# A change to a kernel

A Trainium2 kernel in raw Bass. Each change is traced through the code before it is run; then its result is given, and at the end why.

## The kernel

This version passes the check below. Parts that the changes do not touch are left out, as marked.

~~~python
import concourse.bass as bass
from concourse import mybir
from contextlib import ExitStack
P = 128
def bass_gnn_then_routed_ffn(
    nc: bass.Bass,
    x: bass.AP,
    src: bass.AP,
    dst: bass.AP,
    edge_weight: bass.AP,
    gnn_W1: bass.AP,
    gnn_b1: bass.AP,
# ... lines 13 to 16 left out
    ffn_Wg: bass.AP,
    ffn_bg: bass.AP,
    ffn_Wd: bass.AP,
# ... lines 20 to 26 stand in the diff
    HID = ffn_W1.shape[1]
    NX = ffn_Wg.shape[1]
    KC = C // P
    KH = HID // P
    T = 4
    GE = T * P
    W = 96
    SLOTS = 8
    HALF = SLOTS // 2
    ITERS = -(-E // (GE * SLOTS))
    NG = ITERS * SLOTS
    NH = NG // HALF
    NB = -(-N // P)
    LAST = N - (NB - 1) * P
    NPAD = NB * P
    LEAD = 2
    DEPTH = 5
    AGG = NPAD + W
    GCH = -(-NG // P)
    TBL = NG + 8
    FULL_ROWS = E // GE
    LAST_EDGES = E - FULL_ROWS * GE
    BODY = (GCH - 1) * P
    TAILG = NG - BODY
    NT = NB + NX - 1
    QB = 4
    RING = 2 * QB
    LB = 7
    PAY = HID + C
    FAR = float(NT * P)
    PG = P + NX
    PERB = 512 // PG
    FUSED = 2 * PERB
# ... lines 60 to 76 stand in the diff
            return ctx.enter_context(nc.sbuf_tensor(name, shape, dt))
        def ps(name, shape):
            return ctx.enter_context(nc.psum_tensor(name, shape, f32))
        def sem(name):
            return ctx.enter_context(nc.semaphore(name))
        aggT = sb("aggT", [P, KC, AGG])
# ... lines 83 to 89 stand in the diff
        cur = sb("cur", [P, T])
        woff = sb("woff", [P, KWIN + 1])
        regs = sb("regs", [1, NH, 4], i32)
        wins = sb("wins", [1, NG, 2], i32)
        wg1 = sb("wg1", [P, KC, C])
        wg2 = sb("wg2", [P, KC, C])
        w1 = sb("w1", [P, KC, HID])
        identg = sb("identg", [P, KH, PG])
        b1col = sb("b1col", [P, KH])
        brow = sb("brow", [P, 2 * C + NX])
        zb = sb("zb", [P, C])
        ident = sb("ident", [P, P])
# ... lines 102 to 108 stand in the diff
        rstd = sb("rstd", [P, LNB, T])
        nmr = sb("nmr", [P, LNB, T])
        zeros = sb("zeros", [P, KC, P])
# ... lines 112 to 115 left out
        HT = work[:, 0:HID].rearrange("p (k n) -> p k n", k=KH)
        hid = work[:, HID:2 * HID].rearrange("p (k n) -> p k n", k=KH)
        payh = work[:, 2 * HID:3 * HID]
        w0 = 3 * HID
        xnT = work[:, w0:w0 + C].rearrange("p (k n) -> p k n", k=KC)
        xn2, x1, xb = (work[:, w0 + C * n:w0 + C * (n + 1)] for n in (1, 2, 3))
        hout = payh[:, 0:C]
        bstat = sb("bstat", [P, 6])
        bmv = sb("bmv", [P, 2])
        bstd = sb("bstd", [P, 2])
        lgpart = sb("lgpart", [P, 2, NX])
# ... lines 127 to 138 stand in the diff
            v = flat[:, n * RW:(n + 1) * RW]
            return (v if dt is f32 else v.bitcast(dt)).rearrange("p (c e) -> p c e", c=GCH)
        rdst_i, rsrc_i, rwgt, rdst, rsrc, rrel = table(0, i32), table(1, i32), table(2), table(3), table(4), table(5)
        def gvec(n, dt=f32):
            v = flat[:, 6 * RW + n * GCH:6 * RW + (n + 1) * GCH]
            return v if dt is f32 else v.bitcast(dt)
        def grow(n, dt=f32):
            v = work[0:1, n * GCH * P:(n + 1) * GCH * P]
# ... lines 147 to 157 left out
        payx = flat[:, o2 + QB * C:o2 + QB * C + QB * PAY].rearrange("p (b f) -> p b f", b=QB)
# ... lines 159 to 166 left out
        pA = ps("pA", [P, 2, 512])
# ... lines 168 to 171 left out
        pOV = pZ[:, C:C + KC * W]
        pROW = (pC[0:1, 0:NG], pC[0:1, 512:512 + NG], pT[0:1, 0:NG])
        pL = pT[:, 0:2 * NT]
        pF = pC[:, :].rearrange("p (b n) -> p b n", b=2)[:, :, 0:PERB * PG].rearrange("p b (c g) -> p b c g", g=PG)
        pLG = pA[:, 1, KC * W:KC * W + NX]
        block = ctx.enter_context(nc.Block())
# ... lines 178 to 184 stand in the diff
        s_tchain = sem("dve_table_step")
        s_float = sem("edge_rows_float")
        s_tT = sem("table_transposed")
# ... lines 188 to 192 left out
        s_xin = [sem(f"x_loaded_{i}") for i in range(SLOTS)]
        s_xst = [sem(f"xn_stored_{i}") for i in range(SLOTS)]
# ... lines 195 to 199 left out
        s_na = sem("normalised_by_act")
        s_np = sem("normalised_by_pool")
        s_aggclear = sem("aggT_cleared")
# ... lines 203 to 208 stand in the diff
        s_ovS = [sem(f"overflow_S_ready_{l}") for l in range(2)]
        s_ovmm = [sem(f"overflow_multiplied_{l}") for l in range(2)]
        s_ovadd = [sem(f"overflow_added_{l}") for l in range(2)]
        s_ovc = [sem(f"overflow_window_moved_{l}") for l in range(2)]
        s_stage = [sem(f"block_staged_{l}") for l in range(2)]
        s_z = [sem(f"Z_ready_{l}") for l in range(2)]
        s_zexp = [sem(f"Z_exp_ready_{l}") for l in range(2)]
# ... lines 216 to 222 stand in the diff
        s_xb = sem("x_block_loaded")
        s_tick = sem("dve_tick_step")
# ... lines 225 to 233 left out
        s_lgp = sem("logits_parts_ready")
        s_lg = sem("logits_copied")
# ... lines 236 to 242 stand in the diff
        s_oh = sem("choice_ready")
        s_rank = sem("ranks_ready")
# ... lines 245 to 260 left out
        def need(eng, semaphore, value):
            if isinstance(value, int) and value < 1:
                return
            eng.wait_ge(semaphore, value)
        def hold(eng, semaphore, value):
            if isinstance(value, int) and value < 1:
                return
            eng.wait_ge(semaphore, value)
            if not isinstance(value, int):
                eng.sem_inc(s_held[eng.engine], 1)
        class Steps:
            def __init__(self, eng, semaphore):
                self.eng, self.sem, self.base, self.n = eng, semaphore, 0, 0
            def then(self, ins, own=False):
                self.n += 1
                ins.then_inc(self.sem, 1)
                (hold if own else need)(self.eng, self.sem, self.base + self.n)
# ... lines 278 to 285 left out
        def block_of(j):
            return bass.ds(j * -P + (NB - 1) * P, P)
        def flows(k, j):
            return not isinstance(j, int) or j - k < NB
        def half_flags(eng, h):
            v = eng.value_load(regs[0:1, bass.ds(h, 1), 0], min_val=0, max_val=(1 << 17) - 1)
            return v >> 16, (v >> 8) & 255, v & 255
        def overflow_windows(eng, g):
            ws = eng.value_load(wins[0:1, bass.ds(g, 1), 0], min_val=0, max_val=NG * P)
            we = eng.value_load(wins[0:1, bass.ds(g, 1), 1], min_val=0, max_val=NG * P)
            return ws, we
        def ticks(eng, start, end, tick):
            with eng.If(start < end):
# ... lines 299 to 304 stand in the diff
                return x[bass.ds(c * (T * P), T * P), :].rearrange("(t p) f -> p t f", p=P)
            def xn_chunk(c):
                return xn_d[bass.ds(c * (T * P), T * P), :].rearrange("(t p) f -> p t f", p=P)
            AHEAD = SLOTS - 2
            for c in range(2):
                sp.dma_start(rows[:, c, :, :], x_chunk(c)).then_inc(s_xin[c], 16)
            sp.wait_ge(s_rows_clear, 3)
            for to, frm in ((rdst_i, dst), (rsrc_i, src), (rwgt, edge_weight)):
                sp.dma_start(to[:, 0:GCH - 1, :],
                             frm[0:BODY * GE].rearrange("(c p e) -> p c e", p=P, e=GE)).then_inc(s_rows, 16)
                sp.dma_start(to[0:FULL_ROWS - BODY, GCH - 1, :],
                             frm[BODY * GE:FULL_ROWS * GE].rearrange("(p e) -> p e", e=GE)).then_inc(s_rows, 16)
                sp.dma_start(to[FULL_ROWS - BODY:FULL_ROWS - BODY + 1, GCH - 1, 0:LAST_EDGES],
                             frm[FULL_ROWS * GE:E].rearrange("(a e) -> a e", a=1)).then_inc(s_rows, 16)
            for c in range(2, AHEAD):
                sp.dma_start(rows[:, c, :, :], x_chunk(c)).then_inc(s_xin[c], 16)
            for i in runs(sp, LNI):
                for s in range(SLOTS):
                    c = SLOTS * i + s
                    to = (s + AHEAD) % SLOTS
                    if not isinstance(i, int) or c + AHEAD <= LNC:
                        need(sp, s_xst[to], 16 * (i + 1 if s >= 2 else i))
                        if isinstance(i, int) and c + AHEAD == LNC:
                            sp.dma_start(rows[:, to, 0, :], x[LNC * T * P:(NB - 1) * P, :]).then_inc(s_xin[to], 16)
                            sp.dma_start(rows[0:LAST, to, 1, :], x[(NB - 1) * P:N, :]).then_inc(s_xin[to], 16)
                        else:
                            sp.dma_start(rows[:, to, :, :], x_chunk(c + AHEAD)).then_inc(s_xin[to], 16)
# ... lines 332 to 334 left out
                    sp.dma_start(xn_chunk(c), rows[:, s, :, :]).then_inc(s_xst[s], 16)
            sp.wait_ge(s_nd, LNC + 1)
            sp.wait_ge(s_na, LNC + 1)
            sp.dma_start(xn_d[LNC * T * P:(NB - 1) * P, :], rows[:, 0, 0, :]).then_inc(s_xst[0], 16)
            sp.dma_start(xn_d[(NB - 1) * P:N, :], rows[0:LAST, 0, 1, :]).then_inc(s_xst[0], 16)
            for to, frm in ((wg1, gnn_W1), (wg2, gnn_W2), (w1, ffn_W1),
                            (identg[:, :, P:PG], ffn_Wg)):
                sp.dma_start(to[:, :, :], frm.rearrange("(k p) n -> p k n", p=P)).then_inc(s_w, 16)
            for at, frm in ((0, gnn_b1), (C, gnn_b2), (2 * C, ffn_bg)):
                n = frm.shape[0]
                sp.dma_start(brow[:, at:at + n], frm.rearrange("(a n) -> a n", a=1).to_broadcast([P, n]))\
# ... lines 346 to 388 stand in the diff
                             ffn_Wd[:, k * P:(k + 1) * P, :].rearrange("x p c -> p x c")).then_inc(s_wd, 16)
            sp.dma_start(bd, ffn_bd.rearrange("x (a c) -> a (x c)", a=1).to_broadcast([P, NX * C])).then_inc(s_wd, 16)
            sp.wait_ge(s_out[0], 16 * (NT // QB + 1))
            for q in range(1, QB):
                sp.wait_ge(s_out[q], 16 * (NT // QB))
        @block.gpsimd
        def _(pool):
            pool.memset(rdst_i[0:TAILG, GCH - 1, :], N - 1).then_inc(s_rows_clear, 1)
            pool.memset(rsrc_i[0:TAILG, GCH - 1, :], 0).then_inc(s_rows_clear, 1)
            pool.memset(rwgt[0:TAILG, GCH - 1, :], 0.0).then_inc(s_rows_clear, 1)
            pool.memset(ones[:, :], 1.0).then_inc(s_const, 1)
            pool.wait_ge(s_const, 1)
            pool.affine_select(out=ident[:, :], in_=ones[:, :], compare_op=ALU.is_equal, fill=0.0, base=0,
                               pattern=[[-1, P]], channel_multiplier=1).then_inc(s_const, 1)
            pool.affine_select(out=flip[:, :], in_=ones[:, :], compare_op=ALU.is_equal, fill=0.0, base=-(P - 1),
                               pattern=[[1, P]], channel_multiplier=1).then_inc(s_const, 1)
            pool.affine_select(out=before[:, :], in_=ones[:, :], compare_op=ALU.is_gt, fill=0.0, base=0,
# ... lines 406 to 414 stand in the diff
            for i in runs(pool, LNI):
                for s in range(SLOTS):
                    c = SLOTS * i + s
                    hold(pool, s_nmr, c + 1)
# ... lines 419 to 437 stand in the diff
                                .then_inc(s_gath[layer][s], 16)
            for i in runs(pool, NB // (2 * LB)):
                for n in range(2):
                    c = 2 * i + n
                    hold(pool, s_lmm, c - 1)
                    hold(pool, s_in, c + 1)
# ... lines 444 to 451 stand in the diff
                                        bass.IndirectOffsetOnAxis(ids[:, r:r + 1], 0)).then_inc(s_pg[q], 16)
            def scatter(t, q, r):
                hold(pool, s_o, t + 3)
                pool.indirect_dma_start(out, bass.IndirectOffsetOnAxis(ids[:, r:r + 1], 0), obuf[:, q, :],
                                        None, bounds_check=N - 1, oob_is_err=False).then_inc(s_out[q], 16)
            for q in range(QB):
                gather(q, q, q)
            for i in runs(pool, NT // RING):
# ... lines 460 to 466 left out
        def _(act):
            def copy_table(n):
# ... lines 469 to 471 left out
                at = NG - c * P - cnt
# ... lines 473 to 475 left out
            def root(c, par, n):
                act.wait_ge(s_var, c + 1)
                act.activation(std[:, par, 0:n], mv[:, par, 0:n, 1], ACT.Sqrt, bias=epsc[:, :]).then_inc(s_std, 1)
            def normalise(c, slot, par, n):
                act.wait_ge(s_nmr, c + 1)
                for t in range(1, max(n - 1, 2)):
                    last = act.activation(rows[:, slot, t, :], rows[:, slot, t, :], ACT.Identity,
                                          bias=nmr[:, par, t:t + 1], scale=rstd[:, par, t:t + 1])
                last.then_inc(s_na, 1)
            for i in runs(act, LNI):
# ... lines 486 to 491 stand in the diff
                        normalise(c - 1, (s - 1) % SLOTS, (s - 1) % LNB, T)
            root(LNC, 0, LTAIL)
            normalise(LNC - 1, SLOTS - 1, LNB - 1, T)
            normalise(LNC, 0, 0, LTAIL)
            act.wait_ge(s_tcopied, 3 * GCH)
            act.wait_ge(s_const, NCONST)
            act.wait_ge(s_grow, 1)
            act.activation(aggT[:, 1, :], zeros[:, 0, 0:1].to_broadcast([P, AGG]), ACT.Copy).then_inc(s_aggclear, 1)
# ... lines 500 to 505 left out
            def exponent(layer, j):
                act.wait_ge(s_zb[layer], j + 2)
                act.wait_ge(s_elu[layer], j + 1)
# ... lines 509 to 511 left out
            def tick1(j, h):
                if flows(0, j):
                    stage_block(0, j, h)
                exponent(0, j)
# ... lines 516 to 521 stand in the diff
                if flows(1, j):
                    exponent(1, j)
                if flows(2, j):
                    act.wait_ge(s_var2, j + 1)
# ... lines 526 to 532 stand in the diff
                if flows(4, j):
# ... lines 534 to 547 stand in the diff
                tick2(j, None)
            act.wait_ge(s_dlog, 1)
# ... lines 550 to 561 left out
        def _(dve):
# ... lines 563 to 565 left out
            dve.wait_ge(s_const, 3)
            v.tensor_copy(identg[:, :, 0:P], ident[:, :].unsqueeze(1).to_broadcast([P, KH, P])).then_inc(s_const, 1)
            def tables():
                dve.wait_ge(s_rows, 9 * 16)
                parts = ((P, slice(0, GCH - 1)), (TAILG, slice(GCH - 1, GCH)))
                for n, c in parts:
                    v.tensor_copy(rsrc[0:n, c, :], rsrc_i[0:n, c, :]).then_inc(s_float, 1)
                    tc.then(v.tensor_copy(rdst[0:n, c, :], rdst_i[0:n, c, :]))
                LO, HI, D, Q = gvec(0), gvec(1), gvec(2), gvec(3)
                Di, Qi, NVi = gvec(5, i32), gvec(6, i32), gvec(7, i32)
                tc.then(v.memset(flat[:, 6 * RW:6 * RW + 2 * GCH], 0.0))
# ... lines 577 to 582 stand in the diff
                     .then_inc(s_float, 1)
                assert W == 96
# ... lines 585 to 593 left out
            def statistics(c, slot, par, n):
                for t in range(n):
                    last = v.bn_stats(stats[:, par, t, :], rows[:, slot, t, :])
                lnc.then(last, own=True)
                for t in range(n):
                    last = v.bn_aggr(mv[:, par, t, :], stats[:, par, t, :])
                last.then_inc(s_var, 1)
            def scales(c, slot, par, n):
                dve.wait_ge(s_std, c + 1)
                lnc.then(v.reciprocal(rstd[:, par, 0:n], std[:, par, 0:n]))
                v.scalar_tensor_tensor(out=nmr[:, par, 0:n], in0=mv[:, par, 0:n, 0], scalar=-1.0,
                                       in1=rstd[:, par, 0:n], op0=ALU.mult, op1=ALU.mult).then_inc(s_nmr, 1)
# ... lines 606 to 621 left out
            dve.wait_ge(s_xin[0], 16 * (LNI + 2))
            dve.wait_ge(s_na, LNC - (LNB - 1))
            dve.wait_ge(s_np, LNC - (LNB - 1))
            statistics(LNC, 0, 0, LTAIL)
            scales(LNC - 1, SLOTS - 1, LNB - 1, T)
            scales(LNC, 0, 0, LTAIL)
            def stage_idx(layer, h, half):
                v.tensor_copy(idx[:, half, :, :], tsrc[:, :, bass.ds(h * HALF, HALF)].rearrange("p t g -> p g t"))\
                 .then_inc(s_idx[layer], 1)
            dve.wait_ge(s_tcopied, 3 * GCH)
# ... lines 632 to 637 stand in the diff
            tc.then(v.tensor_copy(LOr[:, 0:NG], pROW[0]))
            tc.then(v.tensor_copy(HIr[:, 0:NG], pROW[1]))
            tc.then(v.tensor_copy(NVf[:, 0:NG], pROW[2]))
            tc.then(v.tensor_tensor_scan(INC[:, 0:NG], NVf[:, 0:NG], NVf[:, 0:NG], 0.0, ALU.add, ALU.bypass))
            tc.then(v.tensor_tensor(STA[:, 0:NG], INC[:, 0:NG], NVf[:, 0:NG], ALU.subtract))
            for r, frm in ((0, STA), (1, INC)):
                tc.then(v.tensor_copy(wins[0:1, :, r], frm[:, 0:NG]))
            LO4 = LOr[:, 0:NG].rearrange("o (h g) -> o h g", g=HALF)
# ... lines 646 to 675 left out
            for sm in (s_zb[0], s_zb[1], s_xn2, s_hb, s_elu[0], s_elu[1], s_var2, s_xTc, s_lg):
                dve.sem_inc(sm, 1)
            dve.sem_inc(s_o, 2)
            dve.wait_ge(s_const, NCONST)
            dve.wait_ge(s_tcopied, 3 * GCH)
# ... lines 681 to 683 left out
            def build_S(layer, g, half):
                dve.wait_ge(s_mm[layer], g + (SLOTS - 1))
                for t in range(T):
                    last = v.tensor_scalar(S[:, half, t, :], iota_w[:, :], tdst[:, t, bass.ds(g, 1)],
                                           twgt[:, t, bass.ds(g, 1)], ALU.is_equal, ALU.mult)
                last.then_inc(s_S[layer], 1)
            def overflow(layer, g, base):
                ws, we = overflow_windows(dve, g)
                with dve.If(ws < we):
                    with dve.Fori(ws, we) as w:
                        k = within(w - ws + 1, 1, KWIN)
                        v.tensor_scalar(cur[:, :], tdst[:, :, bass.ds(g, 1)].rearrange("p t g -> p (t g)"),
                                        woff[:, bass.ds(k, 1)], None, ALU.subtract).then_inc(s_ovc[layer], 1)
                        dve.wait_ge(s_ovc[layer], w + 1)
                        for t in range(T):
                            last = v.tensor_scalar(Sov[:, t, :], iota_w[:, :], cur[:, t:t + 1],
                                                   twgt[:, t, bass.ds(g, 1)], ALU.is_equal, ALU.mult)
                        last.then_inc(s_ovS[layer], 1)
                        dve.wait_ge(s_ovmm[layer], w + 1)
                        at = within(base + k * W, 0, N - 1)
# ... lines 704 to 707 left out
            def edges_half(layer, h, with_overflow):
                for u in range(HALF):
                    g = HALF * h + u
                    if u % 2 == 0:
                        pair = dve.value_load(regs[0:1, bass.ds(h, 1), 1 + u // 2], min_val=0,
                                              max_val=(1 << 2 * PACK) - 1)
                        bases = [nc.s_assert_within(one, 0, N - 1, skip_runtime_bounds_check_because=
                                                    "a dst is below the number of nodes")
                                 for one in (pair & ((1 << PACK) - 1), pair >> PACK)]
                    hold(dve, s_add[layer], g + 2)
                    if with_overflow:
                        overflow(layer, g, bases[u % 2])
                    dve.wait_ge(s_mm[layer], g + 1 + SLOTS)
                    to = aggT[:, :, bass.ds(bases[u % 2], W)]
                    v.tensor_tensor(to, to, pA[:, u % 2, 0:KC * W].rearrange("p (k n) -> p k n", k=KC), ALU.add)\
                     .then_inc(s_add[layer], 1)
                    build_S(layer, g + 2, u % 2)
            def z_biased(layer, j):
                dve.wait_ge(s_z[layer], j + 1)
                dve.wait_ge(s_zexp[layer], j + 1)
                dve.wait_ge(s_elu[layer], j + 1)
                v.tensor_tensor(zb[:, :], pZ[:, 0:C], brow[:, layer * C:(layer + 1) * C], ALU.add)\
                 .then_inc(s_zb[layer], 1)
            def elu(layer, j, to):
# ... lines 732 to 738 stand in the diff
            def tick1(j):
                z_biased(0, j)
                elu(0, j, hout).then_inc(s_elu[0], 1)
                if flows(0, j):
                    dve.wait_ge(s_blkclear, j + 1)
            bc = Steps(dve, s_tick)
            def tick2(j):
                bc.base, bc.n = 3 * j, 0
# ... lines 747 to 757 left out
                if flows(1, j):
                    bc.then(elu(1, j, zb[:, :]))
                if flows(2, j):
                    dve.wait_ge(s_std2, j + 2)
                    bc.then(v.reciprocal(bstd[:, 1:2], bstd[:, 0:1]))
                    dve.wait_ge(s_xT, j + 1)
# ... lines 764 to 770 stand in the diff
                    bc.then(v.bn_stats(bstat[:, :], x1), own=True)
                    v.bn_aggr(bmv[:, :], bstat[:, :]).then_inc(s_var2, 1)
                dve.wait_ge(s_payc, j + 2)
                hold(dve, s_log, j + 2)
# ... lines 775 to 778 left out
                v.tensor_tensor(LG[:, bass.ds(j * -1 + (NB - 1 + DEPTH), 1), :].rearrange("p b e -> p (b e)"), lgpart[:, 0, :],
                                lgpart[:, 1, :], ALU.add).then_inc(s_lg, 1)
            for layer in range(2):
                if layer:
# ... lines 783 to 789 stand in the diff
                for half in range(2):
                    build_S(layer, half, half)
                with dve.Fori(0, ITERS) as i:
                    for half in range(2):
                        h = 2 * i + half
                        ovf, start, end = half_flags(dve, h)
                        with dve.If(ovf > 0):
                            edges_half(layer, h, True)
# ... lines 798 to 806 left out
            dve.wait_ge(s_lg, NB + DEPTH + 1)
            dve.wait_ge(s_mm[1], NG + SLOTS)
            lg = LG[:, 0:NB, :]
            DL, EX, SC, OH, CNT, INC, PL = (gate(n) for n in range(7))
# ... lines 811 to 831 left out
            HB = NB // 2
# ... lines 833 to 835 left out
            for e in range(NX):
                last = v.tensor_tensor_scan(INC[:, :, e], CNT[:, :, e], CNT[:, :, e], 0.0, ALU.add, ALU.bypass)
            gc.then(last)
            gc.then(v.tensor_tensor(PL, INC, CNT, ALU.subtract))
            n_e, tiles, ends, starts, first = (zexp[:, 8 * n:8 * n + NX] for n in range(5))
# ... lines 841 to 850 left out
            for n in range(2):
                half = PL[:, n * HB:(n + 1) * HB, :]
# ... lines 853 to 898 left out
            def output(t, q):
                ec = dve.value_load(etab[0:1, bass.ds(t, 1)], min_val=0, max_val=(NX - 1) * C)
                dve.wait_ge(s_y, t + 3)
                v.tensor_tensor(obuf[:, q, :], pA[:, q % 2, 0:C], bd[:, bass.ds(ec, C)], ALU.add).then_inc(s_yb, 1)
                dve.wait_ge(s_yb, t + 1)
                v.scalar_tensor_tensor(out=obuf[:, q, :], in0=obuf[:, q, :], scalar=lists[:, 1, bass.ds(t, 1)],
                                       in1=payx[:, q, HID:PAY], op0=ALU.mult, op1=ALU.add).then_inc(s_o, 1)
# ... lines 906 to 914 left out
            dve.wait_ge(s_out[0], 16 * (NT // QB))
            output(NT - 1, 0)
        @block.tensor
        def _(pe):
            mm = nc.tensor.matmul
            for layer in range(2):
                pe.sem_inc(s_mm[layer], SLOTS)
            pe.wait_ge(s_const, 3)
            pe.wait_ge(s_gvec, 1)
            for c in range(GCH):
                cnt = P if c < GCH - 1 else TAILG
                at = NG - c * P - cnt
                for to, vector in zip(pROW, (gvec(0), gvec(1), gvec(3))):
                    last = mm(to[:, at:at + cnt], vector[0:cnt, c:c + 1], flip[0:cnt, P - cnt:P],
                              start=True, stop=True)
            last.then_inc(s_grow, 1)
            pe.wait_ge(s_float, 2 + GCH)
            pe.wait_ge(s_rows, 9 * 16)
            n = 0
            for rowtable in (rrel, rsrc, rwgt):
                for c in range(GCH):
                    cnt = P if c < GCH - 1 else TAILG
                    need(pe, s_tcopied, n - 1)
                    for t in range(T):
                        at = (n % 2) * 512 + t * P
                        last = mm(pB[:, at:at + cnt], rowtable[0:cnt, c, t * P:(t + 1) * P],
                                  flip[0:cnt, P - cnt:P], start=True, stop=True)
                    last.then_inc(s_tT, 1)
                    n += 1
            pe.wait_ge(s_tcopied, 3 * GCH)
            pe.wait_ge(s_regs, 1)
            pe.wait_ge(s_const, NCONST)
# ... lines 947 to 956 stand in the diff
                wg = (wg1, wg2)[layer]
                pe.wait_ge(s_stage[layer], j + 2)
                pe.wait_ge(s_zb[layer], j + 2)
                for k in range(KC):
                    last = mm(pZ[:, 0:C], stage[:, k, :], wg[:, k, :], start=(k == 0), stop=(k == KC - 1))
                last.then_inc(s_z[layer], 1)
            def tick1(j):
                z_part(0, j)
            def tick2(j):
                if flows(4, j - 1):
                    pe.wait_ge(s_gelu, j + 1)
                pe.wait_ge(s_payc, j + 1)
# ... lines 969 to 972 left out
                for m in range(FUSED, KH):
                    at = C + (m - FUSED) * P
                    last = nc.tensor.transpose(pT[:, at:at + P], HT[:, m, :], ident[:, :])
                last.then_inc(s_hback, 1)
                for m in range(FUSED, KH):
                    last = mm(pLG, HT[:, m, :], identg[:, m, P:PG], start=(m == FUSED), stop=(m == KH - 1))
                last.then_inc(s_log, 1)
                if flows(3, j):
                    pe.wait_ge(s_hb, j + 2)
                    for m in range(KH):
                        for k in range(KC):
                            last = mm(pB[:, m * P:(m + 1) * P], w1[:, k, m * P:(m + 1) * P], xnT[:, k, :],
                                      start=(k == 0), stop=(k == KC - 1))
                    last.then_inc(s_hT, 1)
                if flows(0, j):
                    z_part(1, j)
                if flows(2, j):
                    pe.wait_ge(s_xn2, j + 2)
                    pe.wait_ge(s_payc, j + 2)
                    for k in range(KC):
# ... lines 993 to 1022 stand in the diff
            pe.wait_ge(s_payc, NB + DEPTH + 1)
            pe.wait_ge(s_hb, NB + 5)
            HB = NB // 2
            for to, what in ((pB, before), (pC, ones)):
                for n in range(2):
                    last = mm(to[:, n * 512:n * 512 + HB * NX], what[:, :],
                              gate(3)[:, n * HB:(n + 1) * HB, :].rearrange("p b e -> p (b e)"), start=True, stop=True)
            last.then_inc(s_rank, 1)
            pe.wait_ge(s_xTc, NB + 3)
            for i in runs(pe, NB // (2 * LB)):
                for n in range(2):
                    pe.wait_ge(s_tile, 2 * i + n + 1)
                    pe.wait_ge(s_tgate, 2 * i + n + 1)
                    for k in range(LB):
                        outer = isinstance(i, int)
                        last = mm(pL, lane_is[:, n, k, :], tile_is[:, n, k, :, :].rearrange("p v n -> p (v n)"),
                                  start=(outer and i == 0 and n == 0 and k == 0),
                                  stop=(outer and i > 0 and n == 1 and k == LB - 1))
                    last.then_inc(s_lmm, 1)
            pe.wait_ge(s_wd, 16 * (KH + 1))
            pe.wait_ge(s_etr, 1)
            def transpose_tile(i, q):
                pe.wait_ge(s_pg[q], 16 * (i + 1))
                for m in range(KH):
                    last = nc.tensor.transpose((pB, pC)[q % 2][:, m * P:(m + 1) * P],
                                               payx[:, q, m * P:(m + 1) * P], ident[:, :])
                last.then_inc(s_eT, 1)
            def expert(t, q):
# ... lines 1051 to 1054 left out
                for m in range(KH):
                    last = mm(pA[:, q % 2, 0:C], HTx[:, q % 2, m, :], wdk[:, m, bass.ds(ec, C)],
                              start=(m == 0), stop=(m == KH - 1))
                last.then_inc(s_y, 1)
# ... lines 1059 to 1082 left out
~~~

## The check

Each version is built for the chip and then run in the instruction-level simulator with its race detector on. The run must end, and the outputs must be finite and agree with the reference within bounds. A version can fail by a data race, a semaphore race, a deadlock, NaN or inf, wrong values, a read of memory that it has not written, or a refusal by the build. The simulator fills memory that was never written with NaN and refuses most reads of bytes that still belong to an earlier tile.

## Change 1, to the kernel above

~~~diff
--- before.py
+++ after.py
@@ -20,7 +20,7 @@
     ffn_bd: bass.AP,
     out: bass.AP,
 ):
-    f32, i32 = mybir.dt.float32, mybir.dt.int32
+    f32, i32, i16, u8 = mybir.dt.float32, mybir.dt.int32, mybir.dt.int16, mybir.dt.uint8
     ALU, ACT, AX = mybir.AluOpType, mybir.ActivationFunctionType, mybir.AxisListType
     N, C = x.shape
     E = dst.shape[0]
@@ -60,17 +60,24 @@
     EPS = 1e-5
     PACK = 14
     KWIN = (N - 1) // W
+    XT = T - 1
+    XSP, XACT, XREGS = 88, 40, 32
+    XPAD = 2 * SLOTS
+    ROWB = 4 * C
     LNC = NB // T
     LNI = LNC // SLOTS
     LNB = 4
     LTAIL = NB - LNC * T
     assert NH - 1 + LEAD >= NB
+    assert N < (1 << 15) and XSP + XACT == P and FULL_ROWS >= NG - SLOTS and NG - SLOTS == BODY
     assert SLOTS == 2 * HALF and HALF == 4 and NB < 256 and NPAD < (1 << PACK)
     assert NB % (2 * LB) == 0 and C + (KH - FUSED) * P <= 512 and 0 < TAILG <= 32 and FULL_ROWS > BODY
     assert LNC == LNI * SLOTS and SLOTS % LNB == 0 and 3 * GCH <= LNC and LTAIL == 2 and NT % RING == 1 and NH < P
     xn_d = nc.dram_tensor("xn_scratch", [N, C], f32, kind="Internal").ap()
-    h1_d = nc.dram_tensor("h1_scratch", [NPAD, C], f32, kind="Internal").ap()
-    pay_d = nc.dram_tensor("pay_scratch", [NPAD, PAY], f32, kind="Internal").ap()
+    h1_d = nc.dram_tensor("h1_scratch", [NPAD + P, C], f32, kind="Internal").ap()
+    pay_d = nc.dram_tensor("pay_scratch", [NPAD + DEPTH * P, PAY], f32, kind="Internal").ap()
+    xp_d = nc.dram_tensor("x_padded", [NPAD, C], f32, kind="Internal").ap()
+    xoff_d = nc.dram_tensor("row_offsets", [XPAD + NG, P], i32, kind="Internal").ap()
     ctx = ExitStack()
     with ctx:
         def sb(name, shape, dt=f32):
@@ -83,7 +90,7 @@
         rows = sb("rows", [P, SLOTS, T, C])
         tdst = sb("tdst", [P, T, TBL])
         twgt = sb("twgt", [P, T, TBL])
-        tsrc = sb("tsrc", [P, T, TBL])
+        tsrc = sb("tsrc", [P, T, TBL], i16)
         idx = sb("idx", [P, 2, HALF, T], i32)
         S = sb("S", [P, 2, T, W])
         Sov = sb("Sov", [P, T, W])
@@ -102,7 +109,6 @@
         flip = sb("flip", [P, P])
         ones = sb("ones", [P, P])
         before = sb("before", [P, P])
-        iota_w = sb("iota_w", [P, W])
         stats = sb("stats", [P, LNB, T, 6])
         mv = sb("mv", [P, LNB, T, 2])
         std = sb("std", [P, LNB, T])
@@ -127,12 +133,14 @@
         LG = sb("LG", [P, NB + DEPTH, NX])
         epsc = sb("epsc", [P, 1])
         prefer = sb("prefer", [P, NX])
-        tnum = sb("tnum", [P, NT])
         iota_p = sb("iota_p", [P, P])
+        iota_w, tnum = iota_p[:, 0:W], iota_p[:, 0:NT]
         node = sb("node", [P, NB])
         lists = sb("lists", [P, 2, NT])
         ids = sb("ids", [P, RING], i32)
         etab = sb("etab", [1, NT], i32)
+        xrow = sb("xrow", [P, C])
+        xoff = [sb(f"xoff_{e}", [1, n], i32) for e, n in (("sp", XSP), ("act", XACT))]
         flat = aggT[:, :, :].rearrange("p k n -> p (k n)")
         RW = GCH * GE
         def table(n, dt=f32):
@@ -178,7 +186,7 @@
         s_held = {e.engine: sem(f"held_{n}") for n, e in
                   (("sync", nc.sync), ("pool", nc.gpsimd), ("dve", nc.vector), ("act", nc.scalar))}
         s_const = sem("constants_ready")
-        NCONST = 12
+        NCONST = 10
         s_rows_clear = sem("edge_rows_padded")
         s_rows = sem("edge_rows_loaded")
         s_w = sem("weights_loaded")
@@ -203,6 +211,11 @@
         s_blkclear = sem("aggT_block_cleared")
         s_idx = [sem(f"indices_staged_{l}") for l in range(2)]
         s_gath = [[sem(f"rows_gathered_{l}_{i}") for i in range(SLOTS)] for l in range(2)]
+        s_xoff = sem("row_offsets_ready")
+        s_xoffst = sem("row_offsets_stored")
+        s_xpad = sem("x_padded_stored")
+        s_ring = [[sem(f"row_offsets_loaded_{l}_{e}") for e in ("sp", "act")] for l in range(2)]
+        s_xrow = [[sem(f"single_rows_loaded_{l}_{e}") for e in ("sp", "act")] for l in range(2)]
         s_S = [sem(f"S_ready_{l}") for l in range(2)]
         s_mm = [sem(f"group_multiplied_{l}") for l in range(2)]
         s_add = [sem(f"group_added_{l}") for l in range(2)]
@@ -216,7 +229,6 @@
         s_zb = [sem(f"Z_biased_{l}") for l in range(2)]
         s_zneg = [sem(f"Z_negative_part_{l}") for l in range(2)]
         s_elu = [sem(f"elu_ready_{l}") for l in range(2)]
-        s_free = [sem(f"elu_store_done_{l}") for l in range(2)]
         s_eln = [sem(f"elu_step_{l}") for l in range(2)]
         s_h1st = sem("h1_stored")
         s_x1st = sem("x1_stored")
@@ -236,7 +248,6 @@
         s_hback = sem("hidden_transposed_back")
         s_payc = sem("hidden_rows_copied")
         s_payst = sem("hidden_rows_stored")
-        s_payfree = sem("hidden_rows_store_done")
         s_gate = sem("dve_gate_step")
         s_dlog = sem("logits_less_max_ready")
         s_gexp = sem("gate_exp_ready")
@@ -299,6 +310,47 @@
                 with eng.Fori(start, end) as j:
                     tick(nc.s_assert_within(j, 0, NB - 1, skip_runtime_bounds_check_because=
                                             "the table's last end is the number of blocks"))
+        def pairs(eng, body):
+            with eng.Fori(0, ITERS // 2) as q:
+                for par in range(2):
+                    body(2 * q + par, par)
+            body(ITERS - 1, (ITERS - 1) % 2)
+        def source_stored(eng, layer):
+            if layer == 0:
+                eng.wait_ge(s_xst[0], 16 * (LNI + 2))
+                for s in range(1, SLOTS):
+                    eng.wait_ge(s_xst[s], 16 * LNI)
+            else:
+                eng.wait_ge(s_h1st, 16 * (NB + 2))
+        def row_buffer(par):
+            return xrow[:, :] if par else rows[:, SLOTS - 1, XT, :]
+        def load_offsets(eng, layer, who, i):
+            n, lane = (XSP, XACT)[who], (0, XSP)[who]
+            row = i * -SLOTS + (XPAD + NG - SLOTS)
+            eng.dma_start(xoff[who][:, :], xoff_d[bass.ds(row, 1), lane:lane + n]).then_inc(s_ring[layer][who], 16)
+        def single_rows(eng, layer, who, i, par, first, last):
+            n, lane = (XSP, XACT)[who], (0, XSP)[who]
+            source = (xn_d, h1_d)[layer].rearrange("n c -> (n c)").bitcast(u8)
+            to = row_buffer(par).bitcast(u8)
+            for at in range(first, last, XREGS):
+                upto = min(at + XREGS, last)
+                if at == 0:
+                    hold(eng, s_mm[layer], SLOTS * i + 1)
+                    hold(eng, s_ring[layer][who], 16 * (i + 1))
+                _, values = nc.values_load_multi_w_load_instructions(
+                    xoff[who][0:1, at:upto], engines=[eng.engine], min_val=0, max_val=(N - 1) * ROWB,
+                    skip_runtime_bounds_check_because="a src is a node's number")
+                if at == 0:
+                    hold(eng, s_xrow[layer][who], 16 * (i * n + 1))
+                if upto == n:
+                    load_offsets(eng, layer, who, i + 1)
+                for k, v in enumerate(values, lane + at):
+                    eng.dma_start(to[k:k + 1, :], source[bass.ds(v, ROWB)].rearrange("(a n) -> a n", a=1))\
+                       .then_inc(s_xrow[layer][who], 16)
+        def start_rows(eng, layer, who):
+            eng.sem_inc(s_xrow[layer][who], 16)
+            load_offsets(eng, layer, who, 0)
+            source_stored(eng, layer)
         @block.sync
         def _(sp):
             def x_chunk(c):
@@ -346,43 +398,12 @@
                   .then_inc(s_w, 16)
             with nc.allow_non_contiguous_dma(reason="1024 bias values, once"):
                 sp.dma_start(b1col[:, :], ffn_b1.rearrange("(k p) -> p k", p=P)).then_inc(s_w, 16)
-            sp.sem_inc(s_free[0], 1)
-            sp.wait_ge(s_elu[0], 2)
-            sp.sem_inc(s_free[0], 1)
-            with sp.Fori(0, NB) as b:
-                sp.wait_ge(s_elu[0], b + 3)
-                sp.dma_start(h1_d[block_of(b), :], hout).then_inc(s_h1st, 16)
-                sp.wait_ge(s_h1st, 16 * (b + 1))
-                sp.sem_inc(s_free[0], 1)
-            sp.sem_inc(s_free[1], 1)
-            sp.sem_inc(s_payfree, 1)
-            sp.wait_ge(s_elu[1], 1)
-            def load_x(j):
-                if isinstance(j, int) and j == 0:
-                    sp.dma_start(xb[0:LAST, :], x[(NB - 1) * P:N, :]).then_inc(s_xb, 16)
-                else:
-                    sp.dma_start(xb, x[block_of(j), :]).then_inc(s_xb, 16)
-            load_x(0)
-            def blocks_io(j, load=None, x1_rows=True, hidden_rows=True):
-                if x1_rows or load is not None:
-                    sp.wait_ge(s_elu[1], j + 2)
-                if load is not None:
-                    load()
-                if x1_rows:
-                    sp.dma_start(pay_d[block_of(j - 1), HID:PAY], x1).then_inc(s_x1st, 16)
-                    sp.wait_ge(s_x1st, 16 * j)
-                sp.sem_inc(s_free[1], 1)
-                sp.wait_ge(s_payc, j + 2)
-                if hidden_rows:
-                    sp.dma_start(pay_d[block_of(j - DEPTH), 0:HID], payh).then_inc(s_payst, 16)
-                    sp.wait_ge(s_payst, 16 * (j - DEPTH + 1))
-                sp.sem_inc(s_payfree, 1)
-            for j in range(DEPTH):
-                blocks_io(j, lambda: load_x(j), x1_rows=j > 0, hidden_rows=False)
-            with sp.Fori(DEPTH, NB) as j:
-                blocks_io(j, lambda: load_x(j))
-            for j in range(NB, NB + DEPTH):
-                blocks_io(j, x1_rows=j == NB)
+            sp.dma_start(xp_d[0:N, :], x[:, :]).then_inc(s_xpad, 16)
+            sp.dma_start(xp_d[N:NPAD, :], x[0:NPAD - N, :]).then_inc(s_xpad, 16)
+            sp.wait_ge(s_xoffst, 3 * 16)
+            for layer in range(2):
+                start_rows(sp, layer, 0)
+                pairs(sp, lambda i, par: single_rows(sp, layer, 0, i, par, 0, XSP))
             sp.wait_ge(s_stage[1], NB + 1)
             for k in range(KH):
                 sp.dma_start(wdk[:, k, :].rearrange("p (x c) -> p x c", x=NX),
@@ -406,9 +427,9 @@
                                pattern=[[1, P]], channel_multiplier=-1).then_inc(s_const, 1)
             for t in (tdst, twgt, tsrc):
                 pool.memset(t[:, :, NG:TBL], 0.0).then_inc(s_tbl_clear, 1)
-            for to, pattern, base, per_lane in ((iota_w, [[1, W]], 0, 0), (woff, [[W, KWIN + 1]], 0, 0),
+            for to, pattern, base, per_lane in ((woff, [[W, KWIN + 1]], 0, 0),
                                                 (prefer, [[-1, NX]], NX, 0), (iota_p, [[1, P]], 0, 0),
-                                                (tnum, [[1, NT]], 0, 0), (node, [[P, NB]], 0, 1)):
+                                                (node, [[P, NB]], 0, 1)):
                 pool.iota(to[:, :], pattern, base=base, channel_multiplier=per_lane,
                           allow_small_or_imprecise_dtypes=True).then_inc(s_const, 1)
             pool.memset(zeros[:, :, :], 0.0).then_inc(s_const, 1)
@@ -419,19 +440,14 @@
                     pool.tensor_scalar(rows[:, s, T - 1, :], rows[:, s, T - 1, :], mv[:, s % LNB, T - 1, 0:1],
                                        rstd[:, s % LNB, T - 1:T], ALU.subtract, ALU.mult).then_inc(s_np, 1)
             for layer, source in ((0, xn_d), (1, h1_d)):
-                if layer == 0:
-                    pool.wait_ge(s_xst[0], 16 * (LNI + 2))
-                    for s in range(1, SLOTS):
-                        pool.wait_ge(s_xst[s], 16 * LNI)
-                else:
-                    pool.wait_ge(s_h1st, 16 * NB)
+                source_stored(pool, layer)
                 with pool.Fori(0, ITERS) as i:
                     for s in range(SLOTS):
                         g = SLOTS * i + s
                         if s % HALF == 0:
                             hold(pool, s_idx[layer], 2 * i + s // HALF + 1)
                         hold(pool, s_mm[layer], g + 1)
-                        for t in range(T):
+                        for t in range(XT if s == SLOTS - 1 else T):
                             at = idx[:, s // HALF, s % HALF, t:t + 1]
                             pool.indirect_dma_start(rows[:, s, t, :], None, source,
                                                     bass.IndirectOffsetOnAxis(at, 0))\
@@ -444,8 +460,8 @@
                     pool.tensor_tensor(tile_is[:, n, :, 1, :], in_tile[:, n, :, :],
                                        per_node(4)[:, bass.ds(c * LB, LB)].unsqueeze(2).to_broadcast([P, LB, NT]),
                                        ALU.mult).then_inc(s_tgate, 1)
-            pool.wait_ge(s_payst, 16 * NB)
-            pool.wait_ge(s_x1st, 16 * NB)
+            pool.wait_ge(s_payst, 16 * (NB + DEPTH + 1))
+            pool.wait_ge(s_x1st, 16 * (NB + 2))
             def gather(t, q, r):
                 hold(pool, s_ids, t + 1)
                 pool.indirect_dma_start(payx[:, q, :], None, pay_d,
@@ -486,6 +502,14 @@
                 for s in range(SLOTS):
                     c = SLOTS * i + s
                     root(c, s % LNB, T)
+                    if isinstance(c, int) and c == LNC - SLOTS:
+                        act.wait_ge(s_xoff, 2)
+                        act.dma_start(xoff_d[XPAD:XPAD + BODY, :].rearrange("(c p) e -> p c e", p=P),
+                                      rsrc_i[:, 0:GCH - 1, XT * P:T * P]).then_inc(s_xoffst, 16)
+                        act.dma_start(xoff_d[XPAD + BODY:XPAD + NG, :],
+                                      rsrc_i[0:TAILG, GCH - 1, XT * P:T * P]).then_inc(s_xoffst, 16)
+                        act.wait_ge(s_const, NCONST)
+                        act.dma_start(xoff_d[0:XPAD, :].bitcast(f32), zeros[0:XPAD, 0, :]).then_inc(s_xoffst, 16)
                     if isinstance(c, int) and c >= LNC - 3 * GCH:
                         copy_table(c - (LNC - 3 * GCH))
                     if not (isinstance(c, int) and c == 0):
@@ -516,6 +540,8 @@
                 if flows(0, j):
                     hold(act, s_stage[0], j + 2)
                     act.activation(aggT[:, :, block_of(j)], zeros[:, :, :], ACT.Copy).then_inc(s_blkclear, 1)
+                act.wait_ge(s_elu[0], j + 2)
+                act.dma_start(h1_d[block_of(j - 1), :], hout).then_inc(s_h1st, 16)
             def tick2(j, h):
                 if flows(0, j):
                     stage_block(1, j, h)
@@ -526,7 +552,7 @@
                     act.wait_ge(s_xn2, j + 1)
                     act.activation(bstd[:, 0:1], bmv[:, 1:2], ACT.Sqrt, bias=epsc[:, :]).then_inc(s_std2, 1)
                 act.wait_ge(s_hback, j + 2)
-                act.wait_ge(s_payfree, j + 1)
+                act.wait_ge(s_payst, 16 * (j + 1))
                 act.activation(payh[:, 0:FUSED * P].rearrange("p (b c n) -> p b c n", b=2, n=P), pF[:, :, :, 0:P],
                                ACT.Copy)
                 act.activation(payh[:, FUSED * P:], pT[:, C:C + (KH - FUSED) * P], ACT.Copy).then_inc(s_payc, 1)
@@ -534,14 +560,32 @@
                     act.wait_ge(s_hb, j + 2)
                     act.wait_ge(s_log, j + 2)
                     act.activation(HT, hid, ACT.Gelu).then_inc(s_gelu, 1)
+                act.wait_ge(s_payc, j + 2)
+                act.dma_start(pay_d[block_of(j - DEPTH), 0:HID], payh).then_inc(s_payst, 16)
+                if flows(1, j):
+                    act.wait_ge(s_elu[1], j + 2)
+                    act.dma_start(pay_d[block_of(j - 1), HID:PAY], x1).then_inc(s_x1st, 16)
+                if flows(0, j):
+                    act.dma_start(xb, xp_d[block_of(j), :]).then_inc(s_xb, 16)
             for sm in (s_stage[0], s_zexp[0], s_stage[1], s_zexp[1], s_std2, s_gelu, s_payc):
                 act.sem_inc(sm, 1)
+            for sm in (s_h1st, s_x1st, s_payst):
+                act.sem_inc(sm, 16)
+            def iteration(layer, i, par):
+                for half in range(2):
+                    if not isinstance(i, int):
+                        single_rows(act, layer, 1, i + 1, 1 - par, half * XACT // 2, (half + 1) * XACT // 2)
+                    h = 2 * i + half
+                    _, start, end = half_flags(act, h)
+                    ticks(act, start, end, lambda j: (tick1, tick2)[layer](j, h))
+            act.wait_ge(s_xoffst, 3 * 16)
+            act.wait_ge(s_xpad, 2 * 16)
             for layer in range(2):
-                with act.Fori(0, ITERS) as i:
-                    for half in range(2):
-                        h = 2 * i + half
-                        _, start, end = half_flags(act, h)
-                        ticks(act, start, end, lambda j: (tick1, tick2)[layer](j, h))
+                start_rows(act, layer, 1)
+                if layer:
+                    act.dma_start(xb, xp_d[block_of(0), :]).then_inc(s_xb, 16)
+                single_rows(act, layer, 1, 0, 0, 0, XACT)
+                pairs(act, lambda i, par: iteration(layer, i, par))
                 if layer == 0:
                     tick1(NB, None)
             for j in range(NB, NB + DEPTH):
@@ -577,6 +621,9 @@
                 for n, c in parts:
                     v.tensor_reduce(LO[0:n, c], rdst[0:n, c, :], axis=AX.X, op=ALU.min)
                     tc.then(v.tensor_reduce(HI[0:n, c], rdst[0:n, c, :], axis=AX.X, op=ALU.max))
+                for n, c in parts:
+                    mine = rsrc_i[0:n, c, XT * P:T * P]
+                    v.tensor_scalar(mine, mine, ROWB.bit_length() - 1, None, ALU.logical_shift_left).then_inc(s_xoff, 1)
                 for c in range(GCH):
                     n = P if c < GCH - 1 else TAILG
                     v.tensor_scalar(rrel[0:n, c, :], rdst[0:n, c, :], LO[0:n, c:c + 1], None, ALU.subtract)\
@@ -632,6 +679,7 @@
             for half in range(2):
                 stage_idx(0, half, half)
             dve.wait_ge(s_grow, 1)
+            dve.wait_ge(s_xoffst, 3 * 16)
             v.memset(aggT[:, 0, :], 0.0).then_inc(s_aggclear, 1)
             dve.wait_ge(s_grow, 1)
             LOr, HIr, NVf, INC, STA = grow(1, i32), grow(0), grow(2), grow(3), grow(4)
@@ -732,7 +780,7 @@
                 dve.wait_ge(s_zexp[layer], j + 2)
                 v.tensor_scalar(zexp[:, :], zexp[:, :], -1.0, None, ALU.add).then_inc(s_eln[layer], 1)
                 if layer == 0:
-                    dve.wait_ge(s_free[0], j + 1)
+                    dve.wait_ge(s_h1st, 16 * (j + 1))
                 dve.wait_ge(s_eln[layer], j + 1)
                 return v.scalar_tensor_tensor(out=to, in0=zb[:, :], scalar=0.0, in1=zexp[:, :],
                                               op0=ALU.max, op1=ALU.add)
@@ -764,7 +812,7 @@
                     v.tensor_scalar(xn2, x1, bmv[:, 0:1], bstd[:, 1:2], ALU.subtract, ALU.mult).then_inc(s_xn2, 1)
                 if flows(1, j):
                     dve.wait_ge(s_xb, 16 * (j + 1))
-                    dve.wait_ge(s_free[1], j + 1)
+                    dve.wait_ge(s_x1st, 16 * (j + 1))
                     dve.wait_ge(s_xn2, j + 2)
                     v.tensor_tensor(x1, zb[:, :], xb, ALU.add).then_inc(s_elu[1], 1)
                     dve.wait_ge(s_elu[1], j + 2)
@@ -783,7 +831,7 @@
                     dve.wait_ge(s_blkclear, NB)
                     dve.wait_ge(s_w, 8 * 16)
                     for s in range(SLOTS):
-                        dve.wait_ge(s_gath[0][s], 16 * T * ITERS)
+                        dve.wait_ge(s_gath[0][s], 16 * (T if s < SLOTS - 1 else XT) * ITERS)
                     for half in range(2):
                         stage_idx(layer, half, half)
                 dve.sem_inc(s_add[layer], 2)
@@ -947,10 +995,11 @@
             for sm in (s_xT, s_hT, s_z[0], s_z[1], s_log, s_hback):
                 pe.sem_inc(sm, 1)
             pe.sem_inc(s_y, 2)
-            def products(slot, Sx, to, semaphore):
+            def products(slot, par, Sx, to, semaphore):
                 for k in range(KC):
                     for t in range(T):
-                        last = mm(to[:, k * W:(k + 1) * W], rows[:, slot, t, k * P:(k + 1) * P], Sx[:, t, :],
+                        edge = row_buffer(par) if slot == SLOTS - 1 and t == XT else rows[:, slot, t, :]
+                        last = mm(to[:, k * W:(k + 1) * W], edge[:, k * P:(k + 1) * P], Sx[:, t, :],
                                   start=(t == 0), stop=(t == T - 1))
                 last.then_inc(semaphore, 1)
             def z_part(layer, j):
@@ -993,30 +1042,36 @@
                         last = nc.tensor.transpose(pT[:, k * P:(k + 1) * P], xn2[:, k * P:(k + 1) * P], ident[:, :])
                     last.then_inc(s_xT, 1)
                 pe.wait_ge(s_lg, j + 2)
-            def edges_half(layer, i, h, half, with_overflow):
+            def edges_half(layer, i, par, h, half, with_overflow):
                 for u in range(HALF):
                     s, g = half * HALF + u, HALF * h + u
-                    pe.wait_ge(s_gath[layer][s], 16 * T * (i + 1))
+                    if s == SLOTS - 1:
+                        pe.wait_ge(s_gath[layer][s], 16 * XT * (i + 1))
+                        for who, n in enumerate((XSP, XACT)):
+                            pe.wait_ge(s_xrow[layer][who], 16 * (i * n + n + 1))
+                    else:
+                        pe.wait_ge(s_gath[layer][s], 16 * T * (i + 1))
                     if with_overflow:
                         ws, we = overflow_windows(pe, g)
                         with pe.If(ws < we):
                             with pe.Fori(ws, we) as w:
                                 pe.wait_ge(s_ovS[layer], w + 1)
-                                products(s, Sov, pOV, s_ovmm[layer])
+                                products(s, par, Sov, pOV, s_ovmm[layer])
                     pe.wait_ge(s_S[layer], g + 1)
                     pe.wait_ge(s_add[layer], g + 1)
-                    products(s, S[:, s % 2, :, :], pA[:, s % 2, :], s_mm[layer])
+                    products(s, par, S[:, s % 2, :, :], pA[:, s % 2, :], s_mm[layer])
             pe.wait_ge(s_w, 8 * 16)
+            def iteration(layer, i, par):
+                for half in range(2):
+                    h = 2 * i + half
+                    ovf, start, end = half_flags(pe, h)
+                    with pe.If(ovf > 0):
+                        edges_half(layer, i, par, h, half, True)
+                    with pe.Else():
+                        edges_half(layer, i, par, h, half, False)
+                    ticks(pe, start, end, (tick1, tick2)[layer])
             for layer in range(2):
-                with pe.Fori(0, ITERS) as i:
-                    for half in range(2):
-                        h = 2 * i + half
-                        ovf, start, end = half_flags(pe, h)
-                        with pe.If(ovf > 0):
-                            edges_half(layer, i, h, half, True)
-                        with pe.Else():
-                            edges_half(layer, i, h, half, False)
-                        ticks(pe, start, end, (tick1, tick2)[layer])
+                pairs(pe, lambda i, par: iteration(layer, i, par))
             for j in range(NB, NB + DEPTH):
                 tick2(j)
             pe.wait_ge(s_oh, 1)
~~~

### Trace

1. Hunks in order.
- Dtypes `i16`, `u8`; constants `XT = 3`, `XSP, XACT, XREGS = 88, 40, 32`, `XPAD = 16`, `ROWB`; `h1_d` and `pay_d` padded; new DRAM `xp_d`, `xoff_d`.
- `tsrc` becomes i16; `iota_w`, `tnum` become views of `iota_p`; new `xrow`, `xoff`; `NCONST` 12 to 10.
- New `s_xoff`, `s_xoffst`, `s_xpad`, `s_ring`, `s_xrow`; `s_free`, `s_payfree` removed.
- Helpers `pairs`, `source_stored`, `row_buffer`, `load_offsets`, `single_rows`, `start_rows`.
- SP: store loops removed, 88 single-row loads per iteration added.
- Pool: two iotas fewer, slot 7 gathers 3 tiles, new `s_payst`/`s_x1st` totals.
- ACT: `xoff_d` stores, the `h1_d`/`pay_d` stores and `xb` loads, 40 single rows.
- DVE: in-place shift of `rsrc_i`, wait on `s_xoffst`, waits moved to `s_h1st`/`s_x1st`, new `s_gath` total.
- PE: `par` passed through, waits on `s_xrow`.

2. Constants. Two `s_const` increments go, and 12 - 2 = 10. Is `iota_p` written before `build_S`? `dve.wait_ge(s_const, NCONST)` precedes it. The wait `act.wait_ge(s_const, NCONST)` in the LN loop needs Pool's constants and the DVE `identg` copy, all ahead of their LN work, so no cycle forms. The shapes are left out. `pairs` covers ITERS exactly when ITERS is odd. `NG - SLOTS == BODY` gives 8(ITERS-1) = 128(GCH-1), so ITERS is odd and TAILG = 8.

3. Shift of `rsrc_i`. The writers are Pool's memset of the tail rows, which SP awaits on `s_rows_clear` before its loads, and the edge DMAs, met by `dve.wait_ge(s_rows, 9 * 16)`. The earlier reader is `v.tensor_copy(rsrc, rsrc_i)`. The `tc.then` on the following `rdst` copy waits on a later instruction of the same FIFO queue, so the copy precedes the shift. ACT reads after `s_xoff >= 2`. `rsrc_i` lies in `aggT` storage. The DVE clear waits `s_xoffst >= 48`. ACT's clear of `aggT[:, 1, :]` has no such wait. `rsrc_i` is table 1, columns RW to 2RW, and `flat` holds over 6RW in KC·AGG columns. With KC = 2, as the two clears imply, AGG > 3RW, so table 1 lies wholly in the DVE's half.

4. Row of `xoff_d`. The `flip` matmuls with `at = NG - c*P - cnt` reverse the tables, so group g is edge row NG-1-g. Slot 7 of iteration i has g = 8i+7, edge row NG-8-8i. The code's `row = XPAD + NG - 8 - 8i` matches. At i = 0 this is edge row BODY, which is full by `FULL_ROWS >= NG - SLOTS`. The extra load for i = ITERS reads row XPAD - 8 = 8, written from `zeros`. Both engines wait `s_xoffst >= 48` first.

5. `s_ring` and `xoff`. One load is in flight at a time, and load i+1 is issued only after the last `values_load` of iteration i. Layer 1's first `load_offsets` overwrites `xoff` after layer 0's trailing load. On SP the trailing load for i = ITERS is issued in the last iteration and nobody waits for `s_ring[0][0] >= 16(ITERS+1)`. `start_rows(sp, 1, 0)` then issues `load_offsets(eng, 1, 0, 0)` into the same `xoff[0][:, :]`.

6. Does anything order these two writes? After the trailing load SP issues the last 24 row DMAs (lanes 64 to 87), then `sem_inc(s_xrow[1][0], 16)`, then the layer-1 load at once. `source_stored` comes after that load, and it waits on `s_h1st` only. The Trainium skill, DMA: Bandwidth & Descriptors, states that two DMAs through one engine and queue are not ordered, and that a later descriptor may finish its write before an earlier one. SP makes no wait on `s_xrow[0][0]` there either. The trailing load writes zeros, and the layer-1 load writes the real offsets of row XPAD+NG-8. This is a write-after-write on `xoff_sp` with no semaphore between the two. It is present on every schedule.

7. The same question on ACT. `iteration(layer, i)` prefetches i+1 while `i` is a register (0 to ITERS-2). The last prefetch is iteration ITERS-1, half 1, where `upto == n` issues the load for ITERS. `s_ring[0][1] >= 16(ITERS+1)` is never awaited, since `iteration(ITERS-1)` has integer `i` and skips `single_rows`. PE waits on `s_xrow[0][1]` for row DMAs issued after it. `start_rows(act, 1, 1)` rewrites `xoff[1]`. Much time passes, yet no wait on `s_ring[0][1]` covers the write.

8. `s_xrow`. It starts at 16. The hold `16(i·n+1)` before iteration i's DMAs needs all of iteration i-1 landed: 16, then 16·89 on SP. PE waits `16(i·n+n+1)`. Can rows of i+1 fill that count early? They are issued only after the hold at exactly that value, so the count is exact. On ACT, half 1 begins at `at = 20`, with no hold, and half 0 of the same prefetch has already held.

9. Row buffers. `hold(s_mm, 8i+1)` with 8 pre-increments means 8i-7 groups are done, that is groups up to 8(i-1). The buffer of parity i was last read by group 8(i-2)+7 = 8i-9, which is covered. At i = 0 of layer 0, `rows[:, 7, 3, :]` is free after `s_xst[7] >= 16·LNI`. In layer 1 (parity 0, last read at ITERS-1) it is free after `s_h1st` reaches its total, which follows `tick1(NB)` and `s_z[0]`, behind PE's last products. Is there a deadlock in ACT's prefetch? For i+1 it needs `s_mm >= 8i+9`, group 8i, which PE reaches after the ticks of half 2i-1. ACT has already served those ticks.

10. `s_h1st`. It is pre-incremented by 16, with stores for j = 0 to NB, giving 16(NB+2) as awaited. `block_of(-1)` starts at NPAD, inside the added P rows. The DVE `elu` j waits 16(j+1), which is store j-1, and store j waits `s_elu[0] >= j+2`. One store is in flight. `s_payst` totals 1 + NB + DEPTH and `s_x1st` totals 1 + NB + 1, both matching Pool's waits. `block_of(-5)` ends at NPAD + 5P, the new size.

11. `xb`. The first load goes out before tick 0, tick j loads block j after `s_elu[1] >= j+2`, and the DVE add j waits 16(j+1), so it reads block j-1 as before. The early stores of `payh` and `hout` (j < DEPTH, j = 0) are new reads. `payh` is written by the copies just before them, and its store waits `s_payc >= j+2`. Whether the dummy ticks' inputs are initialised rests on lines left out. `copy_table` into i16 `tsrc` is also left out; values stay below 2^15 by the assert.

12. Weighing. The counts, indices and moved stores all close. The build-side points are 32 registers per `values_load_multi`, the int32 shift, the i16 table, and SBUF growth of about 1.5 KiB offset by the savings. None shows a printed violation, and the Trainium skill does not give a register limit. The certain fault is the unwaited trailing `load_offsets` of layer 0, followed by layer 1's first load into the same `xoff` tile. It is met on SP at the layer boundary. The forecast is a data race.

Verdict before the run: it fails with a data race (chance of passing: 17 in 100).

### Result

The version failed with a data race.

~~~text
RaceCondition: Single-core race (core 0)
WRITE(xoff_sp) without proper synchronization with prior op WRITE(xoff_sp) that updates row_offsets_loaded_0_sp to 800, but this WRITE only waited on row_offsets_loaded_0_sp >= 784. Both are SDMA packets (numbered per (queue, engine) ring, over the whole run, in the order their producers registered them): prior is packets on HWDGE queue of SP (qSPDynamicHW) engines 0 (#4408 on engine 0); current is packets on HWDGE queue of SP (qSPDynamicHW) engines 0 (#4433 on engine 0): same ring (engine 0), but no packet from #4408 up to (not including) #4433 carries DMB or WB, and a bit on the later packet [cut]
Prior Instruction I-1080 :  SP DMACopy out=[dt.int32@xoff_sp_set:[[88, 1], [1, 88]]] in=[dt.int32@row_offsets_set+1024:[[88, 1], [1, 88]]] queue=qSPDynamicHW mode=Copy oob_is_err=True cce_op=AluOpType.bypass single_packet=False ant_dge_precooked=True  update:S[row_offsets_loaded_0_sp]+=16
Current Instruction I-1106 :  SP DMACopy out=[dt.int32@xoff_sp_set:[[88, 1], [1, 88]]] in=[dt.int32@row_offsets_set+51200:[[88, 1], [1, 88]]] queue=qSPDynamicHW mode=Copy oob_is_err=True cce_op=AluOpType.bypass single_packet=False ant_dge_precooked=True  update:S[row_offsets_loaded_1_sp]+=16
~~~

## Trying a fix

Steps 5 and 6 found this fault: I-1080 raises row_offsets_loaded_0_sp to 800, 16 * (ITERS + 1), while I-1106 follows only the wait for 784. The patch lets each engine await its own trailing load after `pairs`; ACT's has no wait on its semaphore either. The message's last sentence is cut.

~~~diff
--- before.py
+++ after.py
@@ -405,4 +405,5 @@
                 start_rows(sp, layer, 0)
                 pairs(sp, lambda i, par: single_rows(sp, layer, 0, i, par, 0, XSP))
+                sp.wait_ge(s_ring[layer][0], 16 * (ITERS + 1))
             sp.wait_ge(s_stage[1], NB + 1)
             for k in range(KH):
@@ -587,4 +588,5 @@
                 single_rows(act, layer, 1, 0, 0, 0, XACT)
                 pairs(act, lambda i, par: iteration(layer, i, par))
+                act.wait_ge(s_ring[layer][1], 16 * (ITERS + 1))
                 if layer == 0:
                     tick1(NB, None)
~~~

Each layer issues load 0 plus one load per `single_rows` iteration, so ITERS + 1 loads reach exactly the awaited count on both engines. The next layer's write to `xoff` then follows the completed trailing write. These waits depend on issued DMAs alone, so no cycle appears, and no space is added. The remaining risk is a second fault in layer 1, whose moved stores and dummy ticks rest partly on left-out lines. Chance of passing: 76 in 100.

The patched version passed the check.

The run confirms that the two waits cure the fault; the patched version was not run on a chip. The ACT wait was not tested alone. In layer 1 neither wait has a later write to `xoff` to order. SP and ACT give up only running on past the trailing load. In `start_rows` for layer 1, a wait for `s_ring[0][who]` at `16 * (ITERS + 1)` before `load_offsets` should also cure this race, as should leaving out the trailing load; neither was run.

## Why change 1 failed

The rule comes from the Trainium skill, DMA: Bandwidth & Descriptors: a later DMA's write is not ordered after an earlier one's by sharing one ring alone; a wait on the earlier one's semaphore before the later one is issued orders them. Before the change there was no `xoff` to load twice; Pool gathered every source row through `idx`, which DVE wrote and Pool awaited on `s_idx`.

On a chip, zeros landing last would make layer 1's first iteration fetch node 0 on SP's lanes. The page's test of two read-modify-write packets of one row saw no stale data once five or more packets lay between them, but calls that no guarantee, so harm is possible (not run).

The trace in hindsight. Steps 5 and 6 decided it, and what they say of the two loads holds. Step 4 cites the wrong assert: edge row `BODY` is full by the older `FULL_ROWS > BODY`, since `FULL_ROWS >= NG - SLOTS` with `NG - SLOTS == BODY` would also allow `FULL_ROWS == BODY`. Its conclusion stands.

The build doubts of step 12 are settled, since the version built and ran to the layer boundary, and the patched version passed. ITERS = 49, from the awaited count, agrees with the odd count of step 2.

The ACT pair of step 7 was not reported and was not run alone, so no run shows whether it is a race by itself. In the patched version the wait on `s_ring[layer][1]` orders that pair in any case.

Step 3 inferred KC = 2 from the two clears. Step 11 left the dummy ticks' inputs and `copy_table` to left-out lines.

To carry over. When a loop prefetches by DMA for iteration i + 1 into a single buffer, check the load issued by the last iteration. Either leave that load out, or await its semaphore at the final count before the next phase writes that buffer, even from the same queue.
